# Reworking the degree passes: reuse of resident adjacency tiles between the two passes, a scratch output for the row products, and a reordered load schedule

A Trainium2 kernel in raw Bass, reviewed for correctness before it was run.

## The reference

~~~python
import numpy as np
import jax
import jax.numpy as jnp
def _softmax(x, axis=-1):
    return jax.nn.softmax(x, axis=axis)
def _gelu(x):
    return jax.nn.gelu(x, approximate=True)
def _silu(x):
    return jax.nn.silu(x)
def _sigmoid(x):
    return jax.nn.sigmoid(x)
def _layernorm(x, axis=-1, eps=1e-05):
    m = jnp.mean(x, axis=axis, keepdims=True)
    v = jnp.var(x, axis=axis, keepdims=True)
    return (x - m) / jnp.sqrt(v + eps)
def _scatter_add(tgt, idx, src, axis=0):
    return tgt.at[idx].add(src)
def _segment_sum(src, seg, n):
    return jax.ops.segment_sum(src, seg, n)
kernel_name = 'mk_adj_resnorm_d1_adj_r2_083a4a'
def setup_inputs(seed: int=0):
    np.random.seed(seed)
    _w = jnp.asarray
    def _rec_inputs():
        import jax
        import jax.numpy as jnp
        _gk = jax.random.key(seed)
        x = -0.001547 + 1.001 * jax.random.normal(jax.random.fold_in(_gk, 1), (1354, 64), jnp.float32)
        _w = (1.0 + jnp.arange(1354, dtype=jnp.float32)) ** (-0.5)
        _w = _w / _w.mean()
        _pij = jnp.clip(0.0014771 * _w[:, None] * _w[None, :], 0.0, 1.0)
        _a = jax.random.uniform(jax.random.fold_in(_gk, 2), (1354, 1354)) < _pij
        _a = jnp.logical_or(_a, jnp.eye(1354, dtype=bool))
        _af = _a.astype(jnp.float32)
        _af = _af * jax.random.uniform(jax.random.fold_in(_gk, 3), (1354, 1354), jnp.float32, 0.05, 1)
        adj = _af
        return (x, adj)
    x, adj = _rec_inputs()
    def _L0_gnn_setup():
        import jax, jax.numpy as jnp
        import numpy as np
        def _laplacian(A):
            d = jnp.sum(A, axis=-1)
            dinv = 1.0 / jnp.sqrt(d)
            return A * dinv[:, None] * dinv[None, :]
        def _poly(A, theta):
            t = jax.nn.sigmoid(theta)
            N = A.shape[-1]
            P = jnp.eye(N, dtype=A.dtype)
            seg = P
            for i in range(theta.shape[0]):
                seg = seg @ A
                P = P + seg * t[i]
            return P
        key = jax.random.key(seed)
        k1, k2, k3, k4 = jax.random.split(key, 4)
        N, DIN, DOUT, K_CHEB = (2048, 64, 64, 2)
        return {'x': jax.random.normal(k1, (N, DIN), dtype=jnp.float32), 'A': jax.random.uniform(k2, (N, N), dtype=jnp.float32), 'theta': jax.random.normal(k3, (K_CHEB,), dtype=jnp.float32), 'W': jax.random.normal(k4, (DOUT, DIN), dtype=jnp.float32) / np.float32(np.sqrt(DIN)), 'b': jnp.zeros((DOUT,), dtype=jnp.float32), 'k': 4}
    _L0_gnn_all = _L0_gnn_setup()
    _L0_gnn_in = {k: v for k, v in _L0_gnn_all.items() if k in ('theta', 'W', 'b')}
    del _L0_gnn_all
    return {'x': x, 'adj': adj, 'L0_gnn_theta': _L0_gnn_in['theta'], 'L0_gnn_W': _L0_gnn_in['W'], 'L0_gnn_b': _L0_gnn_in['b']}
def reference(x, adj, L0_gnn_theta, L0_gnn_W, L0_gnn_b):
    import jax
    import jax.numpy as jnp
    def _L0_gnn_ref(x, A, theta, W, b, k):
        import jax, jax.numpy as jnp
        import numpy as np
        def _laplacian(A):
            d = jnp.sum(A, axis=-1)
            dinv = 1.0 / jnp.sqrt(d)
            return A * dinv[:, None] * dinv[None, :]
        def _poly(A, theta):
            t = jax.nn.sigmoid(theta)
            N = A.shape[-1]
            P = jnp.eye(N, dtype=A.dtype)
            seg = P
            for i in range(theta.shape[0]):
                seg = seg @ A
                P = P + seg * t[i]
            return P
        S = _laplacian(A)
        S = _poly(S, theta)
        S = _laplacian(S)
        rank = jnp.argsort(jnp.argsort(-S, axis=-1), axis=-1)
        mask = jnp.where(rank < k, jnp.float32(1.0), jnp.float32(0.0))
        S = S * mask
        x = S @ x
        return x @ W.T + b
    x = _layernorm(x + _L0_gnn_ref(x, adj, L0_gnn_theta, L0_gnn_W, L0_gnn_b, 4), axis=-1)
    return x
_drawn_inputs = setup_inputs
def setup_inputs(seed=0):
    import zlib
    import numpy as np
    out = dict(_drawn_inputs(seed))
    spreads = {'L0_gnn_b': (0.0, 0.1)}
    factors = {'L0_gnn_theta': 64.0}
    for name, (base, spread) in spreads.items():
        noise = np.random.default_rng([zlib.crc32(name.encode()), seed]).standard_normal(out[name].shape)
        drawn = base * np.exp(spread * noise) if base else spread * noise
        out[name] = jnp.asarray(drawn.astype(out[name].dtype))
    for name, factor in factors.items():
        out[name] = (out[name] * factor).astype(out[name].dtype)
    return out
~~~

## The kernel before

This version passed the check below.

~~~python
import concourse.bass as bass
import concourse.mybir as mybir
from contextlib import ExitStack
def program(nc, x, adj, adj_tail, adj_t, xw_t, theta, bias, consts, out):
    f32, f32r, u32 = mybir.dt.float32, mybir.dt.float32r, mybir.dt.uint32
    ALU = mybir.AluOpType
    ACT = mybir.ActivationFunctionType
    AX = mybir.AxisListType
    N, C = x.shape
    TOP = 4
    EPS = 1e-5
    T = (N + 127) // 128
    LAST = N - 128 * (T - 1)
    KW = T - 1
    X, Y = KW, KW + 1
    K = KW + 2
    LO_FROM = {X: 64, Y: 96}
    NPAD = 128 * T
    BANK = 512
    CHUNKS = [(c, min(BANK, N - c)) for c in range(0, N, BANK)]
    SET = BANK * len(CHUNKS)
    RING = 4
    QS = 4
    GS = 3
    DIAGS = 128 + 2 * LAST
    HEAD = 6
    def rows(t):
        return 128 if t < T - 1 else LAST
    with ExitStack() as ctx:
        def sb(name, shape, dt=f32):
            return ctx.enter_context(nc.sbuf_tensor(name, shape, dt))
        def sem(name):
            return ctx.enter_context(nc.semaphore(name))
        b_hi = sb("b_hi", [128, K, N], f32r)
        b_lo = sb("b_lo", [128, KW, N], f32r)
        at_raw = sb("at_raw", [128, 2, K, 128])
        at_hi = sb("at_hi", [128, 2, K, 128], f32r)
        at_lo = sb("at_lo", [128, 2, KW, 128], f32r)
        a_ring = sb("a_ring", [128, RING, N])
        q = sb("q", [128, QS, N])
        row_vec = sb("row_vec", [128, N])
        const_sb = sb("const_sb", [128, DIAGS + 2])
        h = sb("h", [128, T, C])
        picked = sb("picked", [128, GS, TOP, C])
        top = sb("top", [128, T, 8])
        top_at = sb("top_at", [128, T, 8], u32)
        coef = sb("coef", [128, T, TOP])
        t_gate = sb("t_gate", [128, 2])
        rowsum = sb("rowsum", [128, K])
        rinv_k = sb("rinv_k", [128, K])
        b_scale = sb("b_scale", [128, K])
        degree = sb("degree", [128, T])
        rinv = sb("rinv", [128, T])
        d = sb("d", [128, T])
        dot = sb("dot", [128, T])
        u = sb("u", [128, T])
        deg2 = sb("deg2", [128, T])
        e = sb("e", [128, T])
        work = sb("work", [128, 4, T])
        to_rows = sb("to_rows", [128, 32])
        in_rows = sb("in_rows", [128, 32])
        stats = sb("stats", [128, 6])
        mean_var = sb("mean_var", [128, T, 2])
        eps = sb("eps", [128, 1])
        std = sb("std", [128, T])
        rstd = sb("rstd", [128, T])
        part_top = sb("part_top", [128, 8 * len(CHUNKS)])
        ident = const_sb[:, 0:128]
        tail_mask = const_sb[:, DIAGS:DIAGS + 2]
        xt_sb = q[0:C, 0, :]
        wt_sb = q[0:C, 1, 0:C]
        bias_sb = q[:, 1, C:2 * C]
        th_sb = q[:, 1, 2 * C:2 * C + 2]
        t0_diags = q[:, 2, 0:DIAGS]
        t0_diag = [q[:, 2, 0:128]] * KW + [q[:, 2, 128:128 + LAST], q[:, 2, 128 + LAST:128 + 2 * LAST]]
        diag = q[:, 2, 512:768].rearrange("p (b i) -> p b i", b=2)
        y_sb = q[:, 3, 0:T * C]
        ps = ctx.enter_context(nc.psum_tensor("ps", [128, 8 * BANK], f32))
        y_ps = ps[:, 2 * SET:2 * SET + T * C]
        y_dram = nc.dram_tensor("y_dram", [N, C], f32, kind="Internal").ap()
        vec_dram = [nc.dram_tensor(f"vec{i}_dram", [NPAD], f32, kind="Internal").ap() for i in range(3)]
        a_in = [sem(f"a_in{i}") for i in range(RING)]
        pair_in = [sem(f"pair_in{k}") for k in range(K)]
        at_in = [sem(f"at_in{i}") for i in range(2)]
        th_in, bias_in, x_in, xw_in, const_in = (
            sem("th_in"), sem("bias_in"), sem("x_in"), sem("xw_in"), sem("const_in"))
        y_mm, y_copied, y_out = sem("y_mm"), sem("y_copied"), sem("y_out")
        gate_ready, cleared, t0_ready, h_init = sem("gate_ready"), sem("cleared"), sem("t0_ready"), sem("h_init")
        rs_ready, rinv_ready, scale_ready = sem("rs_ready"), sem("rinv_ready"), sem("scale_ready")
        bh_full, bl_full, diag_sum, bh_ready, b_ready = (
            sem("bh_full"), sem("bl_full"), sem("diag_sum"), sem("bh_ready"), sem("b_ready"))
        pair_hi = [sem(f"pair_hi{r}") for r in range(2)]
        pair_lo = [sem(f"pair_lo{r}") for r in range(2)]
        masked = sem("masked")
        hi_head, hi_tail = sem("hi_head"), sem("hi_tail")
        lo_head, lo_tail = sem("lo_head"), sem("lo_tail")
        steps_done = sem("steps_done")
        degree_ready = sem("degree_ready")
        sqrt_ready, newton, vec_ready, turned, vec_out, vec_in = (
            sem("sqrt_ready"), sem("newton"), sem("vec_ready"), sem("turned"), sem("vec_out"), sem("vec_in"))
        a_used, dots_done, summed = sem("a_used"), sem("dots_done"), sem("summed")
        tile_done, evacuated, chunk_done = sem("tile_done"), sem("evacuated"), sem("chunk_done")
        scaled, diag_added, maxed, ranked, coef_ready, parts = (
            sem("scaled"), sem("diag_added"), sem("maxed"), sem("ranked"), sem("coef_ready"), sem("parts"))
        gathered = [sem(f"gathered{i}") for i in range(GS)]
        last_picked = [sem(f"last_picked{j}") for j in range(TOP)]
        mixed, h_stats, h_moments = sem("mixed"), sem("h_stats"), sem("h_moments")
        std_ready, rstd_ready, normed, stored = sem("std_ready"), sem("rstd_ready"), sem("normed"), sem("stored")
        block = ctx.enter_context(nc.Block())
        def diag_cols(k):
            cols = slice(k * 128, k * 128 + 128) if k < KW else slice(KW * 128, N)
            return cols, cols.stop - cols.start
        def lows(k):
            return k + 1 if k < KW else k
        @block.sync
        def _(sp):
            def load_a(n):
                if n >= K + RING:
                    sp.wait_ge(a_used, n - K - RING + 1)
                elif n >= RING:
                    sp.wait_ge(bl_full, n - RING + 1)
                if n >= K:
                    k = (n - K) % T
                    src = adj[k * 128:k * 128 + rows(k), :]
                elif n >= KW:
                    src = adj_tail[(n - KW) * 128:(n - KW + 1) * 128, :]
                else:
                    src = adj[n * 128:(n + 1) * 128, :]
                sp.dma_start(a_ring[0:src.shape[0], n % RING, :], src).then_inc(a_in[n % RING], 16)
            def load_pair(m, k):
                if m:
                    sp.wait_ge(pair_hi[0], k + 1)
                    sp.wait_ge(pair_lo[0], lows(k))
                sp.dma_start(at_raw[:, :, k, :], adj_t[m:m + 2, :, k, :].rearrange("b p i -> p b i")
                             ).then_inc(pair_in[k], 16)
            def load_at(m):
                sp.wait_ge(lo_tail, m - 3)
                sp.dma_start(at_raw[:, m % 2, :, :], adj_t[m]).then_inc(at_in[m % 2], 16)
            def spread(i):
                sp.wait_ge(turned, i + 1)
                for g in range(4):
                    sp.dma_start(vec_dram[i].rearrange("(t g c) -> g t c", g=4, c=32)[g],
                                 in_rows[32 * g:32 * g + T, :]).then_inc(vec_out, 16)
                sp.wait_ge(vec_out, 64 * (i + 1))
                if i:
                    sp.wait_ge(dots_done, i)
                sp.dma_start(row_vec[:, :], vec_dram[i][0:N].partition_broadcast(128)).then_inc(vec_in, 16)
            sp.dma_start(th_sb, theta.partition_broadcast(128)).then_inc(th_in, 16)
            for k in range(K):
                load_a(k)
                load_pair(0, k)
                if k >= RING:
                    load_pair(2, k - RING)
            for k in range(K - RING, K):
                load_pair(2, k)
            for n in range(K, K + RING):
                load_a(n)
            spread(0)
            for n in range(K + RING, K + T):
                load_a(n)
            load_at(4)
            load_at(5)
            spread(1)
            for n in range(K + T, K + 2 * T):
                load_a(n)
            spread(2)
            for m in range(6, T):
                load_at(m)
            sp.wait_ge(normed, T - 1)
            sp.dma_start(out[0:(T - 1) * 128, :].rearrange("(t p) c -> p t c", p=128),
                         h[:, 0:T - 1, :]).then_inc(stored, 16)
            sp.wait_ge(normed, T)
            sp.dma_start(out[(T - 1) * 128:N, :], h[0:LAST, T - 1, :]).then_inc(stored, 16)
            sp.wait_ge(stored, 32)
        @block.scalar
        def _(act):
            act.dma_start(const_sb[:, :], consts).then_inc(const_in, 16)
            def row_sum(k):
                act.wait_ge(a_in[k % RING], 16 * (k // RING + 1))
                nc.scalar.activation(b_hi[:, k, :], a_ring[:, k % RING, :], ACT.Copy,
                                     accum_out=rowsum[:, k:k + 1]).then_inc(rs_ready, 1)
            act.wait_ge(th_in, 16)
            nc.scalar.activation(t_gate[:, :], th_sb, ACT.Sigmoid).then_inc(gate_ready, 1)
            row_sum(0)
            for k in range(K):
                if 0 < k < K - 1:
                    row_sum(k + 1)
                act.wait_ge(scale_ready, k + 1)
                act.wait_ge(rs_ready, k + 1)
                nc.scalar.activation(b_hi[:, k, :], a_ring[:, k % RING, :], ACT.Copy,
                                     scale=b_scale[:, k:k + 1]).then_inc(bh_full, 1)
                if k == 0:
                    row_sum(1)
            def root(i):
                act.wait_ge(vec_ready, 3 * i + 1)
                nc.scalar.activation(work[:, 0, :], rinv[:, :], ACT.Sqrt).then_inc(sqrt_ready, 1)
            root(0)
            for m in range(T - 1):
                b = m % 2
                act.wait_ge(tile_done, m + 1)
                if m == 0:
                    act.wait_ge(newton, 4)
                if m == 1:
                    act.wait_ge(h_init, 1)
                if m == 3:
                    act.wait_ge(y_out, 32)
                if m >= QS:
                    act.wait_ge(ranked, m - QS + 1)
                nc.scalar.activation(q[:, m % QS, :], ps[:, b * SET:b * SET + N], ACT.Copy,
                                     scale=d[:, m:m + 1]).then_inc(evacuated, 1)
                if 4 <= m + 2 < T:
                    act.wait_ge(at_in[b], 16 * (m // 2))
                    nc.scalar.activation(at_hi[:, b, 0:HEAD, :], at_raw[:, b, 0:HEAD, :], ACT.Copy).then_inc(hi_head, 1)
                    nc.scalar.activation(at_hi[:, b, HEAD:K, :], at_raw[:, b, HEAD:K, :], ACT.Copy).then_inc(hi_tail, 1)
                if m == 3:
                    root(1)
            act.wait_ge(h_moments, T - 1)
            nc.scalar.activation(std[:, 0:T - 1], mean_var[:, 0:T - 1, 1], ACT.Sqrt, bias=eps[:, :]).then_inc(std_ready, 1)
            act.wait_ge(h_moments, T)
            nc.scalar.activation(std[0:LAST, T - 1:T], mean_var[0:LAST, T - 1, 1:2], ACT.Sqrt,
                                 bias=eps[0:LAST, :]).then_inc(std_ready, 1)
        @block.tensor
        def _(pe):
            pe.wait_ge(xw_in, 16)
            for m in range(T):
                mm = nc.tensor.matmul(y_ps[0:rows(m), m * C:(m + 1) * C], xt_sb[:, m * 128:m * 128 + rows(m)],
                                      wt_sb, start=True, stop=True)
            mm.then_inc(y_mm, 1)
            def products(k):
                return [(at_hi, b_hi), (at_hi, b_lo), (at_lo, b_hi)] if k < KW else [(at_hi, b_hi)]
            def step(b, w, k, base, chunks=CHUNKS, follow=False):
                for n, (left, right) in enumerate(products(k)):
                    if follow and n == 1:
                        pe.wait_ge(b_ready, k + 1)
                        pe.wait_ge(pair_lo[0], k + 1)
                    for c, cw in chunks:
                        mm = nc.tensor.matmul(ps[0:w, base + c:base + c + cw], left[:, b, k, 0:w],
                                              right[:, k, c:c + cw], start=(k == 0 and n == 0), stop=(k == K - 1))
                return mm
            for k in range(K):
                pe.wait_ge(pair_hi[0], k + 1)
                if k < KW:
                    pe.wait_ge(bh_ready, k + 1)
                else:
                    pe.wait_ge(b_ready, k + 1)
                    pe.wait_ge(pair_lo[0], lows(k))
                for m in range(2):
                    mm = step(m, 128, k, m * SET, follow=(m == 0))
                    if k == K - 1:
                        mm.then_inc(tile_done, 1)
                    elif m == 1:
                        mm.then_inc(steps_done, 1)
            with pe.Fori(0, (T - 3) // 2) as i:
                for b in range(2):
                    pe.wait_ge(evacuated, 2 * i + (b + 1))
                    for k in range(K):
                        if k == 0:
                            pe.wait_ge(lo_head, 2 * i + (b + 1))
                        if k == HEAD:
                            pe.wait_ge(lo_tail, 2 * i + (b + 1))
                        mm = step(b, 128, k, b * SET)
                    mm.then_inc(tile_done, 1)
            pe.wait_ge(evacuated, T - 2)
            pe.wait_ge(lo_tail, T - 2)
            for chunk in CHUNKS:
                for k in range(K):
                    mm = step(0, LAST, k, 0, [chunk])
                mm.then_inc(chunk_done, 1)
        @block.vector
        def _(dve):
            nc.vector.memset(eps[:, :], EPS)
            nc.vector.memset(dot[:, :], 1.0)
            nc.vector.memset(to_rows[:, :], 0.0).then_inc(cleared, 1)
            def inverse_of(k):
                dve.wait_ge(rs_ready, k + 1)
                nc.vector.reciprocal(rinv_k[:, k:k + 1], rowsum[:, k:k + 1]).then_inc(rinv_ready, 1)
            def scale_of(k):
                dve.wait_ge(rinv_ready, k + 1)
                nc.vector.tensor_tensor(b_scale[:, k:k + 1], rinv_k[:, k:k + 1], t_gate[:, 1:2],
                                        ALU.mult).then_inc(scale_ready, 1)
            def pair_high(r, k):
                dve.wait_ge(pair_in[k], 16 * (r + 1))
                if r:
                    if k < K - 1:
                        dve.wait_ge(steps_done, k + 1)
                    else:
                        dve.wait_ge(tile_done, 2)
                nc.vector.tensor_copy(at_hi[:, :, k, :], at_raw[:, :, k, :]).then_inc(pair_hi[r], 1)
            def diagonal(k):
                cols, w = diag_cols(k)
                dve.wait_ge(scale_ready, k + 1)
                if k >= 2:
                    dve.wait_ge(b_ready, k - 1)
                nc.vector.scalar_tensor_tensor(diag[:, k % 2, 0:w], a_ring[:, k % RING, cols], b_scale[:, k:k + 1],
                                               t0_diag[k], ALU.mult, ALU.add).then_inc(diag_sum, 1)
            def diagonal_high(k):
                cols, w = diag_cols(k)
                dve.wait_ge(diag_sum, k + 1)
                nc.vector.tensor_copy(b_hi[:, k, cols], diag[:, k % 2, 0:w]).then_inc(bh_ready, 1)
            inverse_of(0)
            dve.wait_ge(const_in, 16)
            dve.wait_ge(gate_ready, 1)
            nc.vector.tensor_scalar(t0_diags, const_sb[:, 0:DIAGS], t_gate[:, 0:1], None, ALU.mult).then_inc(t0_ready, 1)
            scale_of(0)
            pair_high(0, 0)
            dve.wait_ge(t0_ready, 1)
            diagonal(0)
            for k in range(K):
                cols, w = diag_cols(k)
                p = slice(LO_FROM.get(k, 0), 128)
                if 0 < k < K - 1:
                    inverse_of(k + 1)
                dve.wait_ge(bh_full, k + 1)
                if k < KW:
                    diagonal_high(k)
                if 0 < k < K - 1:
                    scale_of(k + 1)
                if k < KW:
                    dve.wait_ge(bh_ready, k + 1)
                lo = b_lo[:, k, :] if k < KW else b_hi[LO_FROM[k]:, k, :]
                nc.vector.scalar_tensor_tensor(lo, a_ring[p, k % RING, :], b_scale[p, k:k + 1],
                                               b_hi[p, k, :].bitcast(f32), ALU.mult, ALU.subtract).then_inc(bl_full, 1)
                if k == 0:
                    inverse_of(1)
                    pair_high(0, 1)
                    scale_of(1)
                elif k + 1 < K:
                    pair_high(0, k + 1)
                dve.wait_ge(bl_full, k + 1)
                if k >= KW:
                    diagonal_high(k)
                if k + 1 < K:
                    diagonal(k + 1)
                dve.wait_ge(bh_ready, k + 1)
                lo = b_lo[:, k, cols] if k < KW else b_hi[p, k, cols]
                nc.vector.tensor_tensor(lo, diag[p, k % 2, 0:w], b_hi[p, k, cols].bitcast(f32),
                                        ALU.subtract).then_inc(b_ready, 1)
                if k == 1:
                    dve.wait_ge(y_mm, 1)
                    nc.vector.tensor_copy(y_sb[:, 0:(T - 1) * C], y_ps[:, 0:(T - 1) * C])
                    nc.vector.tensor_copy(y_sb[0:LAST, (T - 1) * C:], y_ps[0:LAST, (T - 1) * C:]).then_inc(y_copied, 1)
                if k >= RING:
                    pair_high(1, k - RING)
            nc.vector.tensor_copy(degree[:, :], rowsum[:, 0:T]).then_inc(degree_ready, 1)
            dve.wait_ge(degree_ready, 1)
            nc.vector.tensor_copy(degree[64:LAST, T - 1:T], rowsum[64:LAST, Y:Y + 1]).then_inc(degree_ready, 1)
            dve.wait_ge(degree_ready, 2)
            def inverse_root(i, degrees, result):
                nc.vector.reciprocal(rinv[:, :], degrees).then_inc(vec_ready, 1)
                dve.wait_ge(sqrt_ready, i + 1)
                nc.vector.tensor_tensor(work[:, 1, :], work[:, 0, :], work[:, 0, :], ALU.mult).then_inc(newton, 1)
                dve.wait_ge(newton, 4 * i + 1)
                nc.vector.tensor_tensor(work[:, 2, :], work[:, 1, :], degrees, ALU.mult).then_inc(newton, 1)
                dve.wait_ge(newton, 4 * i + 2)
                nc.vector.tensor_scalar(work[:, 3, :], work[:, 2, :], -0.5, 1.5, ALU.mult, ALU.add).then_inc(newton, 1)
                dve.wait_ge(newton, 4 * i + 3)
                nc.vector.tensor_tensor(result, work[:, 3, :], work[:, 0, :], ALU.mult).then_inc(newton, 1)
                dve.wait_ge(newton, 4 * i + 4)
            def turn(i, vector_copied):
                vector_copied.then_inc(vec_ready, 1)
                dve.wait_ge(vec_ready, [2, 3, 5][i])
                if i:
                    dve.wait_ge(vec_out, 64 * i)
                nc.vector.transpose(in_rows[:, :], to_rows[:, :]).then_inc(turned, 1)
            def dots(i):
                dve.wait_ge(vec_in, 16 * (i + 1))
                for k in range(T):
                    n = K + T * i + k
                    p = rows(k)
                    dve.wait_ge(a_in[n % RING], 16 * (n // RING + 1))
                    nc.vector.scalar_tensor_tensor(a_ring[0:p, n % RING, :], a_ring[0:p, n % RING, :], 1.0,
                                                   row_vec[0:p, :], ALU.mult, ALU.mult,
                                                   accum_out=dot[0:p, k:k + 1]).then_inc(a_used, 1)
                dve.wait_ge(a_used, T * (i + 1))
            dve.wait_ge(cleared, 1)
            inverse_root(0, degree[:, :], d[:, :])
            turn(0, nc.vector.tensor_copy(to_rows[:, 0:T], d[:, :]))
            dve.wait_ge(x_in, 32)
            dve.wait_ge(bias_in, 16)
            nc.vector.tensor_tensor(h[:, 0:T - 1, :], h[:, 0:T - 1, :],
                                    bias_sb.unsqueeze(1).broadcast_to([128, T - 1, C]), ALU.add)
            nc.vector.tensor_tensor(h[0:LAST, T - 1, :], h[0:LAST, T - 1, :], bias_sb[0:LAST, :],
                                    ALU.add).then_inc(h_init, 1)
            for k in range(K - RING, K):
                pair_high(1, k)
            dots(0)
            nc.vector.tensor_tensor(u[:, :], dot[:, :], rinv[:, :], ALU.mult).then_inc(dots_done, 1)
            dve.wait_ge(dots_done, 1)
            nc.vector.tensor_scalar(work[:, 1, :], u[:, :], t_gate[:, 1:2], None, ALU.mult).then_inc(summed, 1)
            dve.wait_ge(summed, 1)
            turn(1, nc.vector.scalar_tensor_tensor(to_rows[:, 0:T], d[:, :], t_gate[:, 0:1], work[:, 1, :],
                                                   ALU.mult, ALU.add))
            dots(1)
            nc.vector.tensor_tensor(deg2[:, :], dot[:, :], d[:, :], ALU.mult).then_inc(dots_done, 1)
            dve.wait_ge(dots_done, 2)
            nc.vector.tensor_scalar(deg2[:, :], deg2[:, :], 1.0, None, ALU.add).then_inc(summed, 1)
            dve.wait_ge(summed, 2)
            inverse_root(1, deg2[:, :], e[:, :])
            turn(2, nc.vector.tensor_tensor(to_rows[:, 0:T], d[:, :], e[:, :], ALU.mult))
            dve.wait_ge(vec_in, 48)
            def add_diagonal(m, after):
                p = rows(m)
                mm = slice(m * 128, m * 128 + p)
                dve.wait_ge(scaled, after)
                nc.vector.scalar_tensor_tensor(q[0:p, m % QS, mm], ident[0:p, 0:p], e[0:p, m:m + 1],
                                               q[0:p, m % QS, mm], ALU.mult, ALU.add).then_inc(diag_added, 1)
                dve.wait_ge(diag_added, m + 1)
            def locate(m):
                p = rows(m)
                dve.wait_ge(maxed, m + 1)
                nc.vector.max_index(top_at[0:p, m, :], top[0:p, m, :], q[0:p, m % QS, :]).then_inc(ranked, 1)
                nc.vector.tensor_scalar(coef[0:p, m, :], top[0:p, m, 0:TOP], e[0:p, m:m + 1], None,
                                        ALU.mult).then_inc(coef_ready, 1)
            def rank(m):
                s = q[:, m % QS, :]
                dve.wait_ge(evacuated, m + 1)
                nc.vector.tensor_tensor(s, s, row_vec[:, :], ALU.mult).then_inc(scaled, 1)
                add_diagonal(m, m + 1)
                nc.vector.max(top[:, m, :], s).then_inc(maxed, 1)
                locate(m)
            def rank_last(m):
                p = rows(m)
                for n, (c, cw) in enumerate(CHUNKS):
                    s = q[0:p, m % QS, c:c + cw]
                    dve.wait_ge(chunk_done, n + 1)
                    nc.vector.scalar_tensor_tensor(s, ps[0:p, c:c + cw], d[0:p, m:m + 1], row_vec[0:p, c:c + cw],
                                                   ALU.mult, ALU.mult).then_inc(scaled, 1)
                    if n < len(CHUNKS) - 1:
                        dve.wait_ge(scaled, m + 1 + n)
                    else:
                        add_diagonal(m, m + 1 + n)
                    nc.vector.max(part_top[0:p, 8 * n:8 * n + 8], s).then_inc(parts, 1)
                dve.wait_ge(parts, len(CHUNKS))
                nc.vector.max(top[0:p, m, :], part_top[0:p, :]).then_inc(maxed, 1)
                locate(m)
            def mix(m):
                p = rows(m)
                if m < T - 1:
                    dve.wait_ge(gathered[m % GS], 16 * TOP * (m // GS + 1))
                dve.wait_ge(coef_ready, m + 1)
                for j in range(TOP):
                    if m == T - 1:
                        dve.wait_ge(last_picked[j], 16)
                    if j:
                        dve.wait_ge(mixed, TOP * m + j)
                    nc.vector.scalar_tensor_tensor(h[0:p, m, :], picked[0:p, m % GS, j, :], coef[0:p, m, j:j + 1],
                                                   h[0:p, m, :], ALU.mult, ALU.add).then_inc(mixed, 1)
                dve.wait_ge(mixed, TOP * (m + 1))
                if m:
                    dve.wait_ge(h_moments, m)
                nc.vector.bn_stats(stats[0:p, :], h[0:p, m, :]).then_inc(h_stats, 1)
                dve.wait_ge(h_stats, m + 1)
                nc.vector.bn_aggr(mean_var[0:p, m, :], stats[0:p, :]).then_inc(h_moments, 1)
            def normalise(i, lo, hi):
                p = rows(hi - 1)
                dve.wait_ge(std_ready, i + 1)
                nc.vector.reciprocal(rstd[0:p, lo:hi], std[0:p, lo:hi]).then_inc(rstd_ready, 1)
                dve.wait_ge(rstd_ready, i + 1)
                for m in range(lo, hi):
                    nc.vector.tensor_scalar(h[0:p, m, :], h[0:p, m, :], mean_var[0:p, m, 0:1], rstd[0:p, m:m + 1],
                                            ALU.subtract, ALU.mult).then_inc(normed, 1)
            for i in range((T - 1) // 2):
                rank(2 * i)
                rank(2 * i + 1)
                if i:
                    mix(2 * i - 2)
                    mix(2 * i - 1)
            mix(T - 3)
            mix(T - 2)
            normalise(0, 0, T - 1)
            rank_last(T - 1)
            mix(T - 1)
            normalise(1, T - 1, T)
        @block.gpsimd
        def _(pool):
            def masked_y(y_raw, y_half, ready, count):
                pool.tensor_scalar(y_raw, y_raw, tail_mask[:, 1:2], None, ALU.mult).then_inc(masked, 1)
                pool.tensor_scalar(y_half, y_half.bitcast(f32), tail_mask[:, 0:1], None, ALU.mult).then_inc(masked, 1)
                pool.wait_ge(masked, 2 * count)
                pool.tensor_tensor(y_half, y_half.bitcast(f32), y_raw, ALU.add).then_inc(*ready)
            def pair_low(r, k):
                if k == X:
                    return
                pool.wait_ge(pair_hi[r], k + 1)
                ready = (lo_head, 2) if r and k == HEAD - 1 else (lo_tail, 2) if r and k == Y else (pair_lo[r], 1)
                if k < KW:
                    pool.tensor_tensor(at_lo[:, :, k, :], at_raw[:, :, k, :], at_hi[:, :, k, :].bitcast(f32),
                                       ALU.subtract).then_inc(*ready)
                else:
                    masked_y(at_raw[:, :, Y, :], at_hi[:, :, Y, :], ready, r + 1)
            def low_half(m):
                b = m % 2
                pool.wait_ge(hi_head, m - 3)
                pool.tensor_tensor(at_lo[:, b, 0:HEAD, :], at_raw[:, b, 0:HEAD, :],
                                   at_hi[:, b, 0:HEAD, :].bitcast(f32), ALU.subtract).then_inc(lo_head, 1)
                pool.wait_ge(hi_tail, m - 3)
                pool.tensor_tensor(at_lo[:, b, HEAD:KW, :], at_raw[:, b, HEAD:KW, :],
                                   at_hi[:, b, HEAD:KW, :].bitcast(f32), ALU.subtract)
                masked_y(at_raw[:, b, Y, :], at_hi[:, b, Y, :], (lo_tail, 1), m - 1)
            def gather(m):
                p = rows(m)
                pool.wait_ge(ranked, m + 1)
                if m >= GS:
                    pool.wait_ge(mixed, TOP * (m - GS + 1))
                for j in range(TOP):
                    pool.indirect_dma_start(picked[0:p, m % GS, j, :], None, y_dram,
                                            bass.IndirectOffsetOnAxis(top_at[0:p, m, j:j + 1], 0)
                                            ).then_inc(gathered[m % GS] if m < T - 1 else last_picked[j], 16)
            pool.dma_start(q[0:C, 0:2, :].rearrange("p s n -> p (s n)")[:, 0:N + C], xw_t).then_inc(xw_in, 16)
            pool.wait_ge(const_in, 16)
            for k in range(K):
                pair_low(0, k)
                if k == 2:
                    pool.dma_start(bias_sb, bias.partition_broadcast(128)).then_inc(bias_in, 16)
                    pool.dma_start(h[:, 0:T - 1, :], x[0:(T - 1) * 128, :].rearrange("(t p) c -> p t c", p=128)
                                   ).then_inc(x_in, 16)
                    pool.dma_start(h[0:LAST, T - 1, :], x[(T - 1) * 128:N, :]).then_inc(x_in, 16)
                if k == RING:
                    pool.wait_ge(y_copied, 1)
                    pool.dma_start(y_dram[0:(T - 1) * 128, :].rearrange("(t p) c -> p t c", p=128),
                                   y_sb[:, 0:(T - 1) * C].rearrange("p (t c) -> p t c", c=C)).then_inc(y_out, 16)
                    pool.dma_start(y_dram[(T - 1) * 128:N, :], y_sb[0:LAST, (T - 1) * C:]).then_inc(y_out, 16)
                if k >= RING:
                    pair_low(1, k - RING)
            for k in range(K - RING, K):
                pair_low(1, k)
            low_half(4)
            low_half(5)
            pool.wait_ge(y_out, 32)
            for i in range((T - 1) // 2):
                low_half(i + 6)
                gather(2 * i)
                gather(2 * i + 1)
            gather(T - 1)
def _tail_rows(n):
    import numpy as _np
    whole = n // 128 * 128
    rest = _np.arange(whole + 64, n)
    first = _np.arange(whole, whole + 64)
    mask = _np.zeros((128, 2), _np.float32)
    mask[0:64] = -1, 1
    y = _np.full(128, whole)
    y[0:64] = first
    at = 64
    for at, kind in ((64, (1, 0)), (64 + len(rest), (-1, 1)), (96, (1, 0))):
        y[at:at + len(rest)] = rest
        mask[at:at + len(rest)] = kind
    return _np.concatenate([first, first, y]), mask
_SHAPE = (1354, 64)
def kernel(**inputs):
    import numpy as _np
    import concourse.bacc as _bacc
    from concourse import mybir as _mybir
    from concourse.bass_utils import run_bass_kernel_spmd as _run
    nc = _bacc.Bacc("TRN2", target_bir_lowering=False, num_devices=1)
    adj = _np.asarray(inputs["adj"])
    n = adj.shape[0]
    whole, tiles = n // 128, (n + 127) // 128
    tail, mask = _tail_rows(n)
    adj_t = _np.zeros((tiles, 128, whole + 2, 128), adj.dtype)
    steps = _np.concatenate([_np.arange(whole * 128), tail]).reshape(whole + 2, 128)
    for m in range(tiles):
        part = adj[m * 128:(m + 1) * 128]
        adj_t[m, :, :, 0:part.shape[0]] = part.T[steps].transpose(1, 0, 2)
    ones = _np.zeros((128, 128 + 2 * (n - whole * 128)), _np.float32)
    ones[:, 0:128] = _np.eye(128)
    for s in range(2):
        for p in range(128):
            ones[p, 128 + s * (n - whole * 128) + tail[s * 128 + p] - whole * 128] = 1
    laid_out = {
        "x": inputs["x"], "adj": adj, "adj_tail": adj[tail], "adj_t": adj_t, "xw_t": _np.concatenate([_np.asarray(inputs["x"]).T, _np.asarray(inputs["L0_gnn_W"]).T], axis=1),
        "theta": inputs["L0_gnn_theta"], "bias": inputs["L0_gnn_b"],
        "consts": _np.concatenate([ones, mask], axis=1),
    }
    arrays, args = {}, []
    for name, a in laid_out.items():
        a = _np.ascontiguousarray(a)
        arrays[f"in_{name}"] = a
        args.append(nc.dram_tensor(f"in_{name}", a.shape, _mybir.dt.from_np(a.dtype), kind="ExternalInput").ap())
    args.append(nc.dram_tensor("out_0", _SHAPE, _mybir.dt.float32, kind="ExternalOutput").ap())
    program(nc, *args)
    r = _run(nc, [arrays], core_ids=[0])
    return r.results[0]["out_0"]
~~~

## The change

The two matrix-vector passes in `dots` both stream the eleven row tiles of `adj` through a four-slot ring. The new version leaves the ring intact by writing the products into an idle half of `at_raw`. The second pass then runs backwards from the four tiles still resident and reloads only seven. The load queue is also rearranged: ring prefetches start earlier, the constants move to the sync queue, and the loads of transposed tiles 4 and 5 overlap the vector round trips through DRAM. The scalar engine takes its second square root before it splits tile 5, to suit the later load.

~~~diff
--- before.py
+++ after.py
@@ -19,8 +19,9 @@
     BANK = 512
     CHUNKS = [(c, min(BANK, N - c)) for c in range(0, N, BANK)]
     SET = BANK * len(CHUNKS)
     RING = 4
+    LOADS = K + T + T - RING
     QS = 4
     GS = 3
     DIAGS = 128 + 2 * LAST
     HEAD = 6
@@ -74,8 +75,9 @@
         t0_diags = q[:, 2, 0:DIAGS]
         t0_diag = [q[:, 2, 0:128]] * KW + [q[:, 2, 128:128 + LAST], q[:, 2, 128 + LAST:128 + 2 * LAST]]
         diag = q[:, 2, 512:768].rearrange("p (b i) -> p b i", b=2)
         y_sb = q[:, 3, 0:T * C]
+        products_sb = at_raw[:, 1, :, :].rearrange("p k i -> p (k i)")[:, 0:N]
         ps = ctx.enter_context(nc.psum_tensor("ps", [128, 8 * BANK], f32))
         y_ps = ps[:, 2 * SET:2 * SET + T * C]
         y_dram = nc.dram_tensor("y_dram", [N, C], f32, kind="Internal").ap()
         vec_dram = [nc.dram_tensor(f"vec{i}_dram", [NPAD], f32, kind="Internal").ap() for i in range(3)]
@@ -109,62 +111,69 @@
         block = ctx.enter_context(nc.Block())
         def diag_cols(k):
             cols = slice(k * 128, k * 128 + 128) if k < KW else slice(KW * 128, N)
             return cols, cols.stop - cols.start
+        def ring_slot(n):
+            return n % RING if n < K + T else (K + T - 1 - (n - K - T)) % RING
         def lows(k):
             return k + 1 if k < KW else k
         @block.sync
         def _(sp):
             def load_a(n):
-                if n >= K + RING:
+                if n >= K + T:
+                    sp.wait_ge(a_used, T + 1 + n - K - T)
+                elif n >= K + RING:
                     sp.wait_ge(a_used, n - K - RING + 1)
                 elif n >= RING:
                     sp.wait_ge(bl_full, n - RING + 1)
                 if n >= K:
-                    k = (n - K) % T
+                    k = n - K if n < K + T else LOADS - 1 - n
                     src = adj[k * 128:k * 128 + rows(k), :]
                 elif n >= KW:
                     src = adj_tail[(n - KW) * 128:(n - KW + 1) * 128, :]
                 else:
                     src = adj[n * 128:(n + 1) * 128, :]
-                sp.dma_start(a_ring[0:src.shape[0], n % RING, :], src).then_inc(a_in[n % RING], 16)
+                s = ring_slot(n)
+                sp.dma_start(a_ring[0:src.shape[0], s, :], src).then_inc(a_in[s], 16)
             def load_pair(m, k):
                 if m:
                     sp.wait_ge(pair_hi[0], k + 1)
                     sp.wait_ge(pair_lo[0], lows(k))
                 sp.dma_start(at_raw[:, :, k, :], adj_t[m:m + 2, :, k, :].rearrange("b p i -> p b i")
                              ).then_inc(pair_in[k], 16)
             def load_at(m):
+                if m == 5:
+                    sp.wait_ge(dots_done, 2)
                 sp.wait_ge(lo_tail, m - 3)
                 sp.dma_start(at_raw[:, m % 2, :, :], adj_t[m]).then_inc(at_in[m % 2], 16)
-            def spread(i):
+            def spread(i, meanwhile=None):
                 sp.wait_ge(turned, i + 1)
                 for g in range(4):
                     sp.dma_start(vec_dram[i].rearrange("(t g c) -> g t c", g=4, c=32)[g],
                                  in_rows[32 * g:32 * g + T, :]).then_inc(vec_out, 16)
+                if meanwhile:
+                    load_at(meanwhile)
                 sp.wait_ge(vec_out, 64 * (i + 1))
                 if i:
                     sp.wait_ge(dots_done, i)
                 sp.dma_start(row_vec[:, :], vec_dram[i][0:N].partition_broadcast(128)).then_inc(vec_in, 16)
-            sp.dma_start(th_sb, theta.partition_broadcast(128)).then_inc(th_in, 16)
-            for k in range(K):
+            for k in range(K + RING):
                 load_a(k)
-                load_pair(0, k)
+                if k == 0:
+                    sp.dma_start(th_sb, theta.partition_broadcast(128)).then_inc(th_in, 16)
+                if k < K:
+                    load_pair(0, k)
+                if k == 0:
+                    sp.dma_start(const_sb[:, :], consts).then_inc(const_in, 16)
                 if k >= RING:
                     load_pair(2, k - RING)
-            for k in range(K - RING, K):
-                load_pair(2, k)
-            for n in range(K, K + RING):
-                load_a(n)
             spread(0)
             for n in range(K + RING, K + T):
                 load_a(n)
-            load_at(4)
-            load_at(5)
-            spread(1)
-            for n in range(K + T, K + 2 * T):
+            spread(1, 4)
+            for n in range(K + T, LOADS):
                 load_a(n)
-            spread(2)
+            spread(2, 5)
             for m in range(6, T):
                 load_at(m)
             sp.wait_ge(normed, T - 1)
             sp.dma_start(out[0:(T - 1) * 128, :].rearrange("(t p) c -> p t c", p=128),
@@ -173,9 +182,8 @@
             sp.dma_start(out[(T - 1) * 128:N, :], h[0:LAST, T - 1, :]).then_inc(stored, 16)
             sp.wait_ge(stored, 32)
         @block.scalar
         def _(act):
-            act.dma_start(const_sb[:, :], consts).then_inc(const_in, 16)
             def row_sum(k):
                 act.wait_ge(a_in[k % RING], 16 * (k // RING + 1))
                 nc.scalar.activation(b_hi[:, k, :], a_ring[:, k % RING, :], ACT.Copy,
                                      accum_out=rowsum[:, k:k + 1]).then_inc(rs_ready, 1)
@@ -207,14 +215,14 @@
                 if m >= QS:
                     act.wait_ge(ranked, m - QS + 1)
                 nc.scalar.activation(q[:, m % QS, :], ps[:, b * SET:b * SET + N], ACT.Copy,
                                      scale=d[:, m:m + 1]).then_inc(evacuated, 1)
+                if m == 3:
+                    root(1)
                 if 4 <= m + 2 < T:
                     act.wait_ge(at_in[b], 16 * (m // 2))
                     nc.scalar.activation(at_hi[:, b, 0:HEAD, :], at_raw[:, b, 0:HEAD, :], ACT.Copy).then_inc(hi_head, 1)
                     nc.scalar.activation(at_hi[:, b, HEAD:K, :], at_raw[:, b, HEAD:K, :], ACT.Copy).then_inc(hi_tail, 1)
-                if m == 3:
-                    root(1)
             act.wait_ge(h_moments, T - 1)
             nc.scalar.activation(std[:, 0:T - 1], mean_var[:, 0:T - 1, 1], ACT.Sqrt, bias=eps[:, :]).then_inc(std_ready, 1)
             act.wait_ge(h_moments, T)
             nc.scalar.activation(std[0:LAST, T - 1:T], mean_var[0:LAST, T - 1, 1:2], ACT.Sqrt,
@@ -363,15 +371,23 @@
                     dve.wait_ge(vec_out, 64 * i)
                 nc.vector.transpose(in_rows[:, :], to_rows[:, :]).then_inc(turned, 1)
             def dots(i):
                 dve.wait_ge(vec_in, 16 * (i + 1))
+                if i == 0:
+                    dve.wait_ge(lo_tail, 2)
                 for k in range(T):
-                    n = K + T * i + k
-                    p = rows(k)
-                    dve.wait_ge(a_in[n % RING], 16 * (n // RING + 1))
-                    nc.vector.scalar_tensor_tensor(a_ring[0:p, n % RING, :], a_ring[0:p, n % RING, :], 1.0,
+                    if i == 0:
+                        n, t = K + k, k
+                    else:
+                        n, t = (K + T - 1 - k if k < RING else K + T + k - RING), T - 1 - k
+                    p = rows(t)
+                    s = ring_slot(n)
+                    dve.wait_ge(a_in[s], 16 * sum(ring_slot(j) == s for j in range(n + 1)))
+                    if k or i:
+                        dve.wait_ge(a_used, T * i + k)
+                    nc.vector.scalar_tensor_tensor(products_sb[0:p, :], a_ring[0:p, s, :], 1.0,
                                                    row_vec[0:p, :], ALU.mult, ALU.mult,
-                                                   accum_out=dot[0:p, k:k + 1]).then_inc(a_used, 1)
+                                                   accum_out=dot[0:p, t:t + 1]).then_inc(a_used, 1)
                 dve.wait_ge(a_used, T * (i + 1))
             dve.wait_ge(cleared, 1)
             inverse_root(0, degree[:, :], d[:, :])
             turn(0, nc.vector.tensor_copy(to_rows[:, 0:T], d[:, :]))
~~~

## The check

The check is the build for the chip, then a run in the instruction-level simulator with its race detector on. The run must end, and the outputs must be finite and agree with the reference within bounds. The ways it can end:

A. it passes
B. a data race: two accesses to the same memory (SBUF, PSUM or DRAM) that nothing orders, a PSUM bank conflict among them
C. a semaphore race: a wait that different increments can meet, or an increment or clear that is not ordered with a wait and can change what the wait sees
D. deadlock or hang: instructions wait on each other for ever, whether the build finds the cycle, the simulator stops, or the run times out
E. NaN or inf turns up in an output or on the way
F. wrong values: finite, but they differ from the reference by more than the check allows
G. a read of memory that was never written or still holds another tile's data, or an access out of bounds
H. the build refuses the kernel: no space, an operand or instruction that the hardware rules do not allow, or a check of the builder such as low-precision accumulation
I. the chip stops the program with an error

## The review, before the run

Constants: T=11, LAST=74, KW=10, K=12, RING=4, LOADS=30, N=1354.

**Ring slots and tiles.** Loads 12..22 carry tiles 0..10 in slots `n % 4`, so tiles 7, 8, 9, 10 end in slots 3, 0, 1, 2. `dots(1)` starts with n=22, 21, 20, 19 (t=10, 9, 8, 7; slots 2, 1, 0, 3), which are those same tiles. Loads 23..29 use `LOADS - 1 - n` = tiles 6..0 and `(45 - n) % 4` = slots 2, 1, 0, 3, 2, 1, 0. The consumer's `n = K + T + k - RING`, `t = T - 1 - k` gives the same pairs. The result goes to `dot[0:p, t:t + 1]`, so the reversed order does not permute the degrees. The 74-row tile matches on both sides.

**Ring overwrite.** Load n≥23 waits `a_used >= T + 1 + n - K - T`, which is n-11.
- n=23 waits for 12, the first product of `dots(1)`, which read slot 2.
- n=26 waits for 15, the fourth product, which read slot 3.
- n=27 waits for 16, which consumed load 23.
- n=29 waits for 18, which consumed load 25.

Each wait names exactly the previous reader of the slot.

**`a_in` counts.** The sum over `ring_slot(j) == s` gives 96 for n=22, 112 for n=23 and 96 for n=26, equal to the increments issued on each slot. No slot has two loads in flight, because each reload follows the reader that waited for the previous one.

**Scratch in `at_raw[:, 1]`.** This deserves the least trust. The view holds 1536 columns and 1354 are used.
- Its last input is `load_pair(2, k)`, read by `pair_high(1, k)` and by Pool's `pair_low(1, k)`. `dots(0)` waits `lo_tail >= 2`. Only the Y step raises that, in one increment of 2, after all other second-pair Pool work. The old `load_at` relied on the same semaphore before overwriting this memory.
- Successive products overwrite one another, and `dve.wait_ge(a_used, T * i + k)` orders them.
- `load_at(5)` is the next writer and waits `dots_done >= 2`, raised after `a_used >= 22`.
- `load_at(4)` and `low_half(4)` touch only half 0, so they may overlap `dots(1)`.

**Deadlock.**
- `load_at(4)` now follows `turned >= 2`. The vector engine reaches that with only `root(0)`, the first PE pair and Pool's second-pair work, none of which needs the scalar loop at m=2.
- `load_at(5)` follows `turned >= 3`, which needs `root(1)`. The scalar engine now runs `root(1)` before waiting on `at_in[1]`, so the cycle that the old order would have closed is absent.
- `root(1)` waits `vec_ready >= 4`, which needs `dots(1)` and seven loads. The sync queue issues those before `spread(2, 5)`.
- Tile 3 on PE needs `lo_tail >= 2` and `evacuated >= 2`, both earlier.
- Pool's `low_half(5)` blocks the gathers until `load_at(5)` lands, but nothing upstream needs a gather.

**Early prefetch.** Loads 12..15 now interleave with `load_pair(2, 8..11)`. They still wait `bl_full` at 9..12, after row sums, scaled copies and low halves. `diagonal(10)` and `diagonal(11)` precede those low halves in vector order. The old version leaned on the same order. Nothing that produces `bl_full` 12 needs `load_pair(2, 8..11)`.

**Moved constants and theta.** No wait precedes either DMA on the sync queue. `const_in` and `th_in` still receive 16 each, and `th_sb` lies clear of the `xw_t` destination.

**`row_vec`, `in_rows`, DRAM vectors.** The `vec_out` and `dots_done` waits are intact. `load_at` merely sits between issuing the writes and waiting for them.

**Hardware rules, values.** The product output is fp32 SBUF from partition 0, as are both inputs, which fits the Trainium skill's "VectorE: DVE Perf Modes" rule on matching start quadrants. No allocation is added, and no unwritten memory is read. Each dot has the same inputs and reduction as before.

A 91%, B 3%, C 1%, D 2%, E 0.5%, F 1%, G 0.5%, H 0.5%, I 0.5%.

Forecast: A.

## The result

The version passed the check.

## An earlier try

An earlier version of this change deadlocked:

~~~text
DeadlockException: Deadlock detected!
simulate(): machine quiescent with 53 timeline(s) still parked — deadlock:
  core 0 I-1238: parked on SemWait { wait: SyncWait { sync_type: semaphore, id: 149, ant_name: Some("sqrt_ready"), wait_mode: sem_ge_imm, wait_value: Some(2), wait_reg: None }, receive_overhead_ns: 7 }
  core 0 I-1240: parked on DeviceAcquire { device: Engine { engine: DVE, component: WAIT_STAGE }, role: OTHER, parts: DeviceParts { mask: 65535, mode: 0 } }
  core 0 I-1242: parked on DeviceAcquire { device: Engine { engine: DVE, component: WAIT_STAGE }, role: OTHER, parts: DeviceParts { mask: 65535, mode: 0 } }
  core 0 I-1244: parked on DeviceAcquire { device: Engine { engine: DVE, component: WAIT_STAGE }, role: OTHER, parts: DeviceParts { mask: 65535, mode: 0 } }
  core 0 I-1246: parked on DeviceAcquire { device: Engine { engine: DVE, component: WAIT_STAGE }, role: OTHER, parts: DeviceParts { mask: 65535, mode: 0 } }
  core 0 I-1248: parked on DeviceAcquire { device: Engine { engine: DVE, component: WAIT_STAGE }, role: OTHER, parts: DeviceParts { mask: 65535, mode: 0 } }
[cut]
~~~

From that version to this one:

~~~diff
--- before.py
+++ after.py
@@ -145,11 +145,13 @@
                     sp.wait_ge(dots_done, 2)
                 sp.wait_ge(lo_tail, m - 3)
                 sp.dma_start(at_raw[:, m % 2, :, :], adj_t[m]).then_inc(at_in[m % 2], 16)
-            def spread(i):
+            def spread(i, meanwhile=None):
                 sp.wait_ge(turned, i + 1)
                 for g in range(4):
                     sp.dma_start(vec_dram[i].rearrange("(t g c) -> g t c", g=4, c=32)[g],
                                  in_rows[32 * g:32 * g + T, :]).then_inc(vec_out, 16)
+                if meanwhile:
+                    load_at(meanwhile)
                 sp.wait_ge(vec_out, 64 * (i + 1))
                 if i:
                     sp.wait_ge(dots_done, i)
@@ -167,12 +169,11 @@
             spread(0)
             for n in range(K + RING, K + T):
                 load_a(n)
-            load_at(4)
-            spread(1)
+            spread(1, 4)
             for n in range(K + T, LOADS):
                 load_a(n)
-            spread(2)
-            for m in range(5, T):
+            spread(2, 5)
+            for m in range(6, T):
                 load_at(m)
             sp.wait_ge(normed, T - 1)
             sp.dma_start(out[0:(T - 1) * 128, :].rearrange("(t p) c -> p t c", p=128),
@@ -215,12 +216,12 @@
                     act.wait_ge(ranked, m - QS + 1)
                 nc.scalar.activation(q[:, m % QS, :], ps[:, b * SET:b * SET + N], ACT.Copy,
                                      scale=d[:, m:m + 1]).then_inc(evacuated, 1)
+                if m == 3:
+                    root(1)
                 if 4 <= m + 2 < T:
                     act.wait_ge(at_in[b], 16 * (m // 2))
                     nc.scalar.activation(at_hi[:, b, 0:HEAD, :], at_raw[:, b, 0:HEAD, :], ACT.Copy).then_inc(hi_head, 1)
                     nc.scalar.activation(at_hi[:, b, HEAD:K, :], at_raw[:, b, HEAD:K, :], ACT.Copy).then_inc(hi_tail, 1)
-                if m == 3:
-                    root(1)
             act.wait_ge(h_moments, T - 1)
             nc.scalar.activation(std[:, 0:T - 1], mean_var[:, 0:T - 1, 1], ACT.Sqrt, bias=eps[:, :]).then_inc(std_ready, 1)
             act.wait_ge(h_moments, T)
~~~

## Which parts matter

Each of these was run through the same check:

- the change without its part at lines 144 to 157 (from `sp.wait_ge(vec_out, 64 * (i + 1))`) of the kernel before: deadlocked ("DeadlockException: Deadlock detected! / simulate(): machine quiescent with 5 timeline(s) still parked — deadlock: /   core 0 I-1531: parked on SemWait { wait: SyncWait { sync_type: semaphore, id: 122, ant_name: Some("const_in"), wait_mode: sem_ge_imm, wait_value: Some(16), wait_reg: None }, receive_overhead_ns: 8 }")
- the change without its part at lines 211 to 373 (from `if 4 <= m + 2 < T:`) of the kernel before: deadlocked ("DeadlockException: Deadlock detected! / simulate(): machine quiescent with 60 timeline(s) still parked — deadlock: /   core 0 I-1188: parked on SemWait { wait: SyncWait { sync_type: semaphore, id: 103, ant_name: Some("a_in3"), wait_mode: sem_ge_imm, wait_value: Some(96), wait_reg: None }, receive_overhead_ns: 7 }")

## Why

The riskiest place is the order among the scalar, vector and sync engines around tile 5, and the earlier try decides it. There the scalar trip m = 3 evacuated the tile, waited on `at_in[b]`, split `at_raw`, and only then called `root(1)`. In sync order `load_at(5)` stood behind `spread(2)`, whose first line waits `turned` at 3. The vector engine raises that in `turn(2, ...)`, which comes after `dve.wait_ge(sqrt_ready, i + 1)` inside `inverse_root(1, ...)`.

So the vector engine waited on the scalar, the scalar on the sync queue, and the sync queue on the vector engine. The printed park on `sqrt_ready` with value 2 is the vector link. The other two links are not in the printed part of the output and come from code order.

In the passing version `load_at(5)` still sits behind `turned` at 3, now inside `spread(2, 5)`. The cycle is gone because `root(1)` precedes the `at_in` wait. The diff between the two versions also moves the loads, but that alone would leave the cycle closed by reading. The root move alone was not run.

The second place is the agreement between loads and consumer. The run without lines 211 to 373 kept the old `dots`, and also the old place of `root(1)`, with the new loads; the printed park belongs to `dots`, which the vector engine runs before `inverse_root(1, ...)`. In `dots(1)`, k = 0, the old index is n = 23, slot 3, waiting for 96. Loads 3, 7, 11, 15 and 19 had given slot 3 five increments, 80 in all. The next load on that slot is 26, and sync reaches it only after load 23, which waits `a_used` at 12. After `dots(0)` that count is 11, and the vector engine cannot raise it. The printed park on `a_in3` at 96 matches.

In the passing version both sides use `ring_slot`. The second pass begins on resident loads 22, 21, 20 and 19, whose increments have already arrived. Each reload waits for the product that freed its slot: `sp.wait_ge(a_used, T + 1 + n - K - T)`.

The run without lines 144 to 157 lost the constants. The scalar queue's DMA was already removed and the sync queue's replacement was left out, so `const_in` never reached 16. This shows only that the two halves of the move belong together. The same part holds the `if meanwhile:` lines, so that run had no `load_at(4)` or `load_at(5)` either, and the printed park says nothing on `load_at(4)` inside `spread(1, 4)`.

The third place is `products_sb`, which lies in half 1 of `at_raw`. Reuse needs it, because products written in place would have destroyed the four resident tiles. Pool's second-pair reads finish before `lo_tail` rises by 2, and `dve.wait_ge(lo_tail, 2)` waits for that. No other wait before the first product orders the last of those Pool reads (steps 7 to 9) against the vector writes, so leaving it out would let the products overwrite data still being split. `dve.wait_ge(a_used, T * i + k)` orders successive writes to the scratch.

The next writer, `load_at(5)`, waits `dots_done` at 2. Behind `spread(2, 5)` that is already implied by `turned` at 3, since `turn(2, ...)` follows `dve.wait_ge(dots_done, 2)`.

The values hold because the result column follows the tile, `dot[0:p, t:t + 1]`, and loads 23 to 29 carry tiles 6 down to 0. Keeping column k in the reversed pass would assign degrees to the wrong tiles.

The evidence does not settle the scratch waits, the result column or the earlier ring prefetch one by one. None was run alone, so they rest on the code and on the pass with the race detector on.

## On a chip

No chip run is shown, and the pass says nothing about whether the kernel became faster. The Trainium skill's "DMA: Bandwidth & Descriptors" says that DMAs on one queue are not ordered on completion, so on a chip the reordered loads rely on their semaphores. By the code, the waits on the reordered loads and on the vector round trips ask for the full counts of 16 per DMA.

## The review in hindsight

The review was right, and the deciding step was: "The scalar engine now runs `root(1)` before waiting on `at_in[1]`, so the cycle that the old order would have closed is absent." The earlier try deadlocked with that old order and parked on `sqrt_ready` at 2, as the step implies.

The ring counts were also sound. They compared increments with waits at three loads on slots 2 and 3 (96, 112 and 96), and the run with the old `dots` shows what happens when the two sides disagree. The scratch paragraph named the last reader, the wait on it and the next writer. No real flaw stands out. The scratch, called the place deserving the least trust, was not tested by any of the runs with a part left out.

## What to carry to other kernels

When a load is moved behind a later handshake, list what each engine does in code order before it signals that handshake, and see whether one of them first waits for the moved load; here a square root queued behind the split of tile 5 closed the cycle. When a ring's load order changes, recount each slot's increments against the consumer's waits, since new loads with the old consumer deadlocked. When an initial DMA moves to another queue, check that exactly one copy remains.
